# A change to a kernel

A Trainium2 kernel in raw Bass. Each change is traced through the code before it is run; then its result is given, and at the end why.

## The inputs

From the reference program:

~~~python
kernel_name = 'mk_vit_tower_postln_d1_tok_img1024_r4_6b3ebd'
~~~

The reference program's inputs, by name, type and shape:

~~~text
x: float32 [16, 3, 96, 96]
L0_tok_W_lin: float32 [256, 768]
L0_tok_b_lin: float32 [256]
L0_tok_class_token: float32 [1, 1, 256]
L0_tok_position_embeddings: float32 [1, 37, 256]
L0_attn_Wq: float32 [256, 1024]
L0_attn_Wk: float32 [256, 1024]
L0_attn_Wv: float32 [256, 512]
L0_attn_Wa: float32 [256, 8]
L0_attn_Wb: float32 [256, 8]
L0_attn_Wg: float32 [256, 512]
L0_attn_Wo: float32 [512, 256]
L0_attn_A_log: float32 [8]
L0_attn_dt_bias: float32 [8]
L0_attn_conv_q: float32 [1024, 4]
L0_attn_conv_k: float32 [1024, 4]
L0_attn_conv_v: float32 [512, 4]
L0_attn_o_norm_w: float32 [64]
L0_ffn_weight_q: int8 [256, 256]
L0_ffn_weight_scale: float32 [256]
L0_ffn_bias: float32 [256]
~~~

## The kernel

This version passes the check below. Parts that the changes do not touch are left out, as marked.

~~~python
from contextlib import ExitStack
import numpy as np
import concourse.bass as bass
from concourse import mybir
F32 = mybir.dt.float32
BF16 = mybir.dt.bfloat16
I8 = mybir.dt.int8
I32 = mybir.dt.int32
ALU = mybir.AluOpType
ACT = mybir.ActivationFunctionType
AX = mybir.AxisListType
P = 128
NSEQ, T, TP = 16, 37, 40
NT = NSEQ * TP
SPT = 3
TT = SPT * TP
NTILE = -(-NSEQ // SPT)
NTP = NTILE * TT
D = 256
DC = D // P
NF = 6
NPATCH = T - 1
H, KD, VD = 8, 128, 64
NPAIR = H // 2
KS = 4
BL = 10
NB = TP // BL
HSEQ = NSEQ // 2
HTOK = HSEQ * T
HALF = SPT * TT
EPS_NORM2 = 1e-12
EPS_RMS = 1e-5
EPS_LN = 1e-5
EPS_Q = 1e-6
MAGIC = 12582912.0
NR = (BL - 1) * (BL - 1)
TRI = 2 * BL
C_ID = 0
C_IDB = C_ID + P
C_ME = C_IDB + NT
C_MD = C_ME + NT
C_BO = C_MD + NT
C_LOC = C_BO + TT
C_TI = C_LOC + BL
C_END = C_TI + 2 * NTILE * BL
PART = 32
KPART = 2 * PART + H
LN_STEPS = 2 * SPT + 1
Q_STEPS = SPT + 2
def tiles_of(half):
    return [(n, min(TT, NT - n * TT), (n - half * SPT) * TT) for n in range(half * SPT, (half + 1) * SPT)]
ZEROED = 2 + 2 * 5 + 2 + 4 + 4
def first(pair):
    return isinstance(pair, int) and pair == 0
def last(pair):
    return isinstance(pair, int) and pair == NPAIR - 1
def rows_of(n):
    return min(TT, NT - n * TT)
def vit_layer(nc, xT, wlin, wq, wk, wv, wg, wab, wo, pos, vecs, taps, adt, onw, consts, sels, wffn, fvec, out):
    with ExitStack() as ctx:
        def sb(name, shape, dt=F32):
            return ctx.enter_context(nc.sbuf_tensor(name, shape, dt))
        def bank(name, dt=F32):
            return ctx.enter_context(nc.psum_tensor(name, [P, 2048 // mybir.dt.size(dt)], dt))
        def sem(name):
            return ctx.enter_context(nc.semaphore(name))
# ... lines 67 to 79 left out
        wo_sb = sb("wo_sb", [P, NPAIR, D])
# ... lines 81 to 84 left out
        hT = sb("hT", [P, DC, NTP])
# ... lines 86 to 96 left out
        parts = sb("parts", [KPART, NT], BF16)
        sel32 = sb("sel32", [KPART, H * TT])
        sel = sb("sel", [KPART, H * TT], BF16)
        XPW = KS - 1 + NT
        xp = [sb(f"xp{c}", [P, XPW]) for c in range(5)]
        conv = [sb(f"conv{c}", [P, NT]) for c in range(5)]
        kqv = [sb(n, [P, NTP]) for n in ("kTa", "kTb", "qTa", "qTb", "vT")]
        kT, qT, vT = kqv[0:2], kqv[2:4], kqv[4]
        qsq = [sb(f"qsq{h}", [P, NTP]) for h in range(2)]
        gate = sb("gate", [TT, NTILE, 2 * VD])
        n2 = sb("n2", [TT, 2 * NTILE])
        n2r = sb("n2r", [TT, 2 * NTILE])
        rk2 = sb("rk2", [TT, 2 * NTILE])
        cs = sb("cs", [TT, 2 * NTILE])
        eq = sb("eq", [TT, NPAIR * 2 * NTILE])
        kn = sb("kn", [TT, 2 * NTILE])
        half_c = sb("half_c", [TT, 2 * NTILE])
        mhalf_c = sb("mhalf_c", [TT, 2 * NTILE])
        dec = [sb(f"dec{h}", [TT, NT]) for h in range(2)]
        Xf = [sb(f"Xf{h}", [TT, NT]) for h in range(2)]
        Xd = [sb(f"Xd{h}", [TT, NTP]) for h in range(2)]
        EMs = sb("EMs", [TT, 2, 2, NTP])
        EM = [EMs[:, h, :, :] for h in range(2)]
# ... lines 120 to 128 left out
        ZP = [ZPs[:, h, :, :, :] for h in range(2)]
        R = sb("R", [TT, NTILE, 2, VD])
# ... lines 131 to 137 left out
        OT = sb("OT", [P, NPAIR * NTP])
# ... lines 139 to 141 left out
        def tiles_in(flat, j=0):
            return flat[0:TT, j * NTILE * D:(j + 1) * NTILE * D].rearrange("p (n d) -> p n d", d=D)
# ... lines 144 to 163 left out
        ident = cst[:, C_ID:C_ID + P]
# ... lines 165 to 171 left out
        PA = [bank("PA0"), bank("PA1")]
        PS = [bank("PS0"), bank("PS1")]
        PR = ctx.enter_context(nc.psum_tensor("PR", [P, 2, 512], F32))
        PRF = PR[:, :, :].rearrange("p b n -> p (b n)")
        PQ = NTILE * NR
        PYV = ctx.enter_context(nc.psum_tensor("PYV", [P, 2, 512], F32))
        PY = [PYV[:, 0, :], PYV[:, 1, :]]
        def in_group(banks, n):
            i = n % SPT
            return banks[i // 2][0:TT, (i % 2) * D:(i % 2 + 1) * D]
        PX = [in_group(PA, n) if n < SPT else in_group((PR[:, 0, :], PR[:, 1, :]), n) for n in range(NTILE)]
        PF = [in_group(PY, n) for n in range(NTILE)]
        PQT = [PS[n // SPT][:, :].bitcast(BF16)[:, (n % SPT) * DC * TT:(n % SPT + 1) * DC * TT]
# ... lines 185 to 215 left out
        scores_read = sem("scores_read")
# ... lines 217 to 227 left out
        zp_copied = sem("zp_copied")
# ... lines 229 to 231 left out
        gate_silu = sem("gate_silu")
        osq_done = sem("osq_done")
        o_step = sem("o_step")
        og_made = sem("og_made")
        onrm_made = sem("onrm_made")
        ogn_made = sem("ogn_made")
        otrans_done = sem("otrans_done")
        ot_copied = sem("ot_copied")
        wo_ready = sem("wo_ready")
# ... lines 241 to 261 left out
        def _(sp):
# ... lines 263 to 267 left out
            with sp.Fori(1, NPAIR) as q:
                sp.wait_ge(proj_done, q * 10 - 10 + 4)
                sp.dma_start(wk_sb[:, :, :], wk[bass.ds(q, 1)].rearrange("a p c n -> (a p) c n")).then_inc(wk_loaded, 16)
                sp.wait_ge(proj_done, q * 10 - 10 + 8)
                sp.dma_start(wq_sb[:, :, :], wq[bass.ds(q, 1)].rearrange("a p c n -> (a p) c n")).then_inc(wq_loaded, 16)
                sp.wait_ge(proj_done, q * 10)
                sp.dma_start(wv_sb[:, :, :], wv[bass.ds(q, 1)].rearrange("a p c n -> (a p) c n")).then_inc(wv_loaded, 16)
            tiled = out[0:NT // TT * TT, :].rearrange("(n p) d -> p n d", p=TT)
            sp.wait_ge(res_made, SPT)
# ... lines 277 to 283 left out
        def _(gp):
            gp.memset(hT[:, :, :], 0.0).then_inc(zeroed, 1)
            gp.memset(OT[:, :].rearrange("p (k t) -> p k t", t=NTP)[:, :, NT:], 0.0).then_inc(zeroed, 1)
            for c in range(5):
                gp.memset(xp[c][:, :], 0.0).then_inc(zeroed, 1)
# ... lines 289 to 300 left out
            def off_diagonal(h, v):
                gp.wait_ge(scores_read, v * 8 + 2 * h + 2)
                gp.tensor_tensor(EM[h][:, 0, 0:NT], Xf[h][:, :], mask_e, ALU.mult).then_inc(et_made, 1)
            def k_norm(v):
                gp.wait_ge(blk_step, v * 6 + 3)
                gp.tensor_tensor(kn[:, :], n2[:, :], half_c[:, :], ALU.pow).then_inc(kn_made, 1)
            def o_scale(h, u):
                gp.wait_ge(o_step, u * 4 + 2 * h + 2)
                gp.tensor_tensor(onrm[h][:, :], omean[h][:, :], mhalf_c[:, 0:NTILE], ALU.pow).then_inc(onrm_made, 1)
                gp.wait_ge(onrm_made, u * 2 + h + 1)
                gp.wait_ge(og_made, u * 2 + h + 1)
                gp.tensor_tensor(ogn[:, :, h, :], og[h][:, :, :],
                                 onrm[h][:, :].unsqueeze(2).broadcast_to([TT, NTILE, VD]),
                                 ALU.mult).then_inc(ogn_made, 1)
            def body(u, v):
                if v is not None:
                    off_diagonal(0, v)
                    off_diagonal(1, v)
                    k_norm(v)
                if u is not None:
                    o_scale(0, u)
                    o_scale(1, u)
# ... lines 323 to 327 left out
            def deviation(g, norm):
                step, rs, made = ((ln1_step, rs1, rs1_made), (ln2_step, rs2, rs2_made))[norm]
                gp.wait_ge(step, (g + 1) * LN_STEPS)
                gp.tensor_tensor(rs[:, g * SPT:(g + 1) * SPT], ve[:, norm, g * SPT:(g + 1) * SPT],
                                 mhalf_c[:, 0:SPT], ALU.pow).then_inc(made, 1)
            def with_bias(n):
                gp.wait_ge(h1_made, n + 1)
                gp.tensor_tensor(h1b[:, n, :], h1[:, n, :], fv_sb[:, 1, :], ALU.add).then_inc(h1b_made, 1)
# ... lines 336 to 342 left out
        def _(act):
# ... lines 344 to 351 left out
            act.dma_start(wv_sb[:, :, :], wv[0]).then_inc(wv_loaded, 16)
            act.dma_start(wo_sb[:, :, :], wo).then_inc(tail_loaded, 16)
            act.dma_start(wf8[:, :], wffn).then_inc(tail_loaded, 16)
            act.dma_start(fv_sb[:, :, :], fvec.unsqueeze(0).broadcast_to([TT, 2, D])).then_inc(tail_loaded, 16)
            act.dma_start(onw_sb[:, :], onw).then_inc(tail_loaded, 16)
            def copy_xp(c, half, w):
                act.wait_ge(proj_done, w * 10 + 2 * c + half + 1)
                if not first(w):
                    act.wait_ge(conv_tap[c], w * 3)
                dst = xp[c][:, KS - 1:XPW].rearrange("p (n t) -> p n t", t=TP)
                act.activation(dst[:, half * HSEQ:(half + 1) * HSEQ, 0:T],
                               PA[half][:, 0:HTOK].rearrange("p (n t) -> p n t", t=T),
                               ACT.Copy).then_inc(xp_copied, 1)
            def tap0(c, w):
                act.wait_ge(xp_copied, w * 10 + 2 * c + 2)
                if not first(w):
                    act.wait_ge(silu_done[c], w)
                act.activation(conv[c][:, 0:NT], xp[c][:, 0:NT], ACT.Copy,
                               scale=tap_sb[:, bass.ds(w * (5 * KS) + c * KS, 1)]).then_inc(conv0_made[c], 1)
            def silu(c, w):
                act.wait_ge(conv_tap[c], w * 3 + 3)
                if not first(w):
                    if c < 4:
                        act.wait_ge(scores_done, w * 8 - 2 + 2 * (c % 2))
                    else:
                        act.wait_ge(vtrans_done, w * 2)
                act.activation(kqv[c][:, 0:NT], conv[c][:, 0:NT], ACT.Silu).then_inc(silu_done[c], 1)
            def square_q(h, v):
                act.wait_ge(silu_done[2 + h], v + 1)
                if not first(v):
                    act.wait_ge(qnorm_done, v)
                act.activation(qsq[h][:, 0:NT], qT[h][:, 0:NT], ACT.Square).then_inc(sq_done, 1)
            def gate_half(half, u):
                act.wait_ge(gate_done, u * 2 + half + 1)
                if last(u):
                    act.wait_ge(og_made, u * 2)
                act.activation(gate[:, half * SPT:(half + 1) * SPT, :],
                               PA[half][0:TT, 0:SPT * 2 * VD].rearrange("p (n v) -> p n v", v=2 * VD),
                               ACT.Silu).then_inc(gate_silu, 1)
            def copy_zp(h, j, u):
                act.wait_ge(zp_done, u * 6 + 3 * h + j + 1)
                act.activation(ZP[h][:, 2 * j:2 * j + 2, :, :].rearrange("p n m t -> p (n m t)"),
                               PS[(3 * h + j) % 2][0:TT, 0:4 * TT], ACT.Copy).then_inc(zp_copied, 1)
            def square_o(h, u):
                act.wait_ge(solve_done, u * 8 + 6 + h + 1)
                act.activation(osq[h][:, :, :].rearrange("p n v -> p (n v)"), PY[h][0:TT, 0:NTILE * VD],
                               ACT.Square).then_inc(osq_done, 1)
            def copy_ot(half, u):
                act.wait_ge(otrans_done, u * 2 + half + 1)
                n = HALF if half == 0 else NT - HALF
                act.activation(OT[:, bass.ds(u * NTP + half * HALF, n)], (PS if last(u) else PA)[half][:, 0:n],
                               ACT.Copy).then_inc(ot_copied, 1)
            act.wait_ge(small_loaded, 16 * 5)
            act.activation(expA[:, :], adt_sb[:, 0:1], ACT.Exp).then_inc(alpha_act, 1)
            act.wait_ge(zeroed, ZEROED)
            copy_xp(0, 0, 0)
            copy_xp(0, 1, 0)
            tap0(0, 0)
            act.wait_ge(alphaz_done, 2)
            for j in range(2):
# ... lines 412 to 435 left out
            def body(u, v, w):
                U, V, W = u is not None, v is not None, w is not None
                if W: copy_xp(0, 0, w)
                if U: copy_zp(0, 0, u)
                if U: copy_zp(0, 1, u)
                if W: copy_xp(0, 1, w)
                if U: copy_zp(0, 2, u)
                if U: copy_zp(1, 0, u)
                if V: silu(2, v)
                if U: copy_zp(1, 1, u)
                if U: copy_zp(1, 2, u)
                if U and not W: gate_half(0, u)
                if U and not W: gate_half(1, u)
                if V: square_q(0, v)
                if W: tap0(0, w)
                if V: silu(3, v)
                if W: copy_xp(1, 0, w)
                if V: square_q(1, v)
                if W: copy_xp(1, 1, w)
                if V: silu(4, v)
                if W: tap0(1, w)
                if W: copy_xp(2, 0, w)
                if W: copy_xp(2, 1, w)
                if W: tap0(2, w)
                if U: square_o(0, u)
                if U: square_o(1, u)
                if U and W: gate_half(0, u)
                if U and W: gate_half(1, u)
                if W: silu(0, w)
                if W: copy_xp(3, 0, w)
                if W: copy_xp(3, 1, w)
                if W: tap0(3, w)
                if W: silu(1, w)
                if W: copy_xp(4, 0, w)
                if W: copy_xp(4, 1, w)
                if U and not W: gate_half(0, v)
                if U and not W: gate_half(1, v)
                if U: copy_ot(0, u)
                if U: copy_ot(1, u)
                if W: tap0(4, w)
            body(None, 0, 1)
            with act.Fori(0, NPAIR - 2) as p:
                body(p, p + 1, p + 2)
            body(NPAIR - 2, NPAIR - 1, None)
            for h in range(2):
                for j in range(3):
# ... lines 482 to 485 left out
            copy_ot(1, NPAIR - 1)
            def norm1(n):
                act.wait_ge(nm1_made, n // SPT + 1)
                act.activation(h1[:, n, :], PX[n], ACT.Identity, bias=nm1[:, n:n + 1],
                               scale=rs1[:, n:n + 1]).then_inc(h1_made, 1)
            def rounded(n):
                act.wait_ge(q_step, (n // SPT + 1) * Q_STEPS)
                act.activation(hr[:, n, :], h1[:, n, :], ACT.Copy, bias=MAGIC, scale=rqs[:, n:n + 1]).then_inc(hr_made, 1)
            def integers(n):
                act.wait_ge(hr_made, n + 1)
                act.activation(hq[:, n, :], hr[:, n, :], ACT.Copy, bias=-MAGIC).then_inc(hq_made, 1)
            def norm2(n):
                act.wait_ge(nmr_made, n // SPT + 1)
                act.activation(res[:, n, :], x2[:, n, :], ACT.Identity, bias=nmr[:, n:n + 1],
                               scale=rs2[:, n:n + 1]).then_inc(res_made, 1)
            for n in range(SPT):
                norm1(n)
            for g in range(2):
                t = g * SPT
                rounded(t)
                rounded(t + 1)
                integers(t)
                rounded(t + 2)
                integers(t + 1)
                integers(t + 2)
                if g == 0:
                    for n in range(SPT, NTILE):
                        norm1(n)
            for n in range(NTILE):
                norm2(n)
        @block.vector
        def _(dve):
            dve.wait_ge(small_loaded, 16 * 5)
            for m in range(DC):
                dve.tensor_scalar(posb[:, m, :], pos_sb[:, m, 1:T], vec_sb[:, 0, m:m + 1], None, ALU.add).then_inc(h_step, 1)
            dve.tensor_tensor(clsp[:, :], vec_sb[:, 1, :], pos_sb[:, :, 0], ALU.add).then_inc(h_step, 1)
            dve.wait_ge(zeroed, ZEROED)
            dve.wait_ge(h_step, 3)
            hv = hT[:, :, 0:NT].rearrange("p c (n t) -> p c n t", t=TP)
            for m in range(DC):
                dve.tensor_copy(hv[:, m, :, 0], clsp[:, m:m + 1].broadcast_to([P, NSEQ])).then_inc(h_step, 1)
# ... lines 527 to 535 left out
            def tap(c, j, w):
                if j == 1:
                    dve.wait_ge(conv0_made[c], w + 1)
                else:
                    dve.wait_ge(conv_tap[c], w * 3 + j - 1)
                dve.scalar_tensor_tensor(conv[c][:, 0:NT], xp[c][:, j:j + NT],
                                         tap_sb[:, bass.ds(w * (5 * KS) + c * KS + j, 1)],
                                         conv[c][:, 0:NT], ALU.mult, ALU.add).then_inc(conv_tap[c], 1)
            def taps(c, w):
                for j in range(1, KS):
                    tap(c, j, w)
            dve.wait_ge(alpha_act, 1)
            dve.tensor_scalar(negA[:, :], expA[:, :], -1.0, None, ALU.mult).then_inc(alpha_dve, 1)
            dve.wait_ge(alpha_act, 3)
            for j in range(2):
# ... lines 551 to 556 left out
            dve.wait_ge(beta_dve, 2)
            dve.tensor_scalar(beta[:, :, :].rearrange("p n h -> p (n h)"), rbeta[:, :], 2.0, None, ALU.mult).then_inc(beta_dve, 1)
            taps(0, 0)
            dve.wait_ge(alpha_act, 5)
# ... lines 561 to 577 left out
            def scan(h, v):
                dve.wait_ge(spread_a_done, v * 2 + h + 1)
                if not first(v):
                    dve.wait_ge(scores_read, v * 8)
                dve.tensor_tensor_scan(dec[h][:, :], PRF[0:TT, 0:NT], idb, 0.0,
                                       ALU.mult, ALU.add).then_inc(decay_scanned, 1)
            def a_half(h, half, v):
                n = HALF if half == 0 else NT - HALF
                k = 2 * h + half
                dve.wait_ge(decay_scanned, v * 2 + h + 1)
                dve.wait_ge(scores_done, v * 8 + k + 1)
                dve.tensor_tensor(Xf[h][:, half * HALF:half * HALF + n], PS[k % 2][0:TT, 0:n],
                                  dec[h][:, half * HALF:half * HALF + n], ALU.mult).then_inc(scores_read, 1)
            def own_block(h, v):
                dve.wait_ge(scores_read, v * 8 + 2 * h + 2)
                dve.tensor_tensor(Xd[h][:, 0:NT], Xf[h][:, :], mask_d, ALU.mult).then_inc(xd_made, 1)
            def gather(h, v):
                dve.wait_ge(xd_made, v * 2 + h + 1)
                dve.tensor_reduce(xg[:, h, :, :], Xd[h][:, :].rearrange("p (n b m) -> p n m b", b=SPT * NB, m=BL),
                                  AX.X, ALU.add).then_inc(xg_made, 1)
            def m_half(h, half, v):
                n = HALF if half == 0 else NT - HALF
                k = 4 + 2 * h + half
                dve.wait_ge(scores_done, v * 8 + k + 1)
                dve.tensor_tensor(EM[h][:, 1, half * HALF:half * HALF + n], PS[k % 2][0:TT, 0:n],
                                  dec[h][:, half * HALF:half * HALF + n], ALU.mult).then_inc(scores_read, 1)
            def block_scales(v):
                b = v * 6
                dve.wait_ge(xg_made, v * 2 + 2)
                dve.tensor_tensor(xgd[:, :, :], xg[:, :, :, :].rearrange("p h n m -> p (h n) m"),
                                  place.unsqueeze(1).broadcast_to([TT, 2 * NTILE, BL]), ALU.mult).then_inc(blk_step, 1)
                dve.wait_ge(blk_step, b + 1)
                dve.tensor_reduce(n2r[:, :], xgd[:, :, :], AX.X, ALU.add).then_inc(blk_step, 1)
# ... lines 611 to 615 left out
                dve.tensor_tensor(cs[:, :].rearrange("p (h n) -> p h n", h=2), rk2[:, :].rearrange("p (h n) -> p h n", h=2),
                                  beta[:, :, bass.ds(v * 2, 2)].rearrange("p n h -> p h n"), ALU.mult).then_inc(blk_step, 1)
                dve.wait_ge(blk_step, b + 5)
                dve.tensor_tensor(xgc[:, :, :, :].rearrange("p h n m -> p (h n) m"),
                                  xg[:, :, :, :].rearrange("p h n m -> p (h n) m"),
                                  cs[:, :].unsqueeze(2).broadcast_to([TT, 2 * NTILE, BL]), ALU.mult).then_inc(blk_step, 1)
            def q_norm(v):
                dve.wait_ge(qnorm_done, v + 1)
                dve.tensor_scalar(eq[:, bass.ds(v * (2 * NTILE), 2 * NTILE)], PR[0:TT, 1, PQ:PQ + 2 * NTILE],
                                  EPS_NORM2, EPS_RMS, ALU.max, ALU.mult).then_inc(eq_made, 1)
            def spread(h, v):
                dve.wait_ge(blk_step, v * 6 + 6)
                dve.tensor_tensor(spr[h][:, :].rearrange("p (n m u) -> p n m u", m=BL - 1, u=BL - 1),
                                  xgc[:, h, :, 1:BL].unsqueeze(3).broadcast_to([TT, NTILE, BL - 1, BL - 1]),
                                  place[:, 0:BL - 1].unsqueeze(1).unsqueeze(1).broadcast_to([TT, NTILE, BL - 1, BL - 1]),
                                  ALU.mult).then_inc(spread_made, 1)
            def sub_start(v):
                if not first(v):
                    dve.wait_ge(t0_made, v * 2)
                dve.tensor_copy(tri[:, :, :, :].rearrange("p h n u -> p (h n u)"), tri_init).then_inc(tri_step, 1)
            def sub_product(m, v):
                entries = PR[0:TT, :, 0:NTILE * NR].rearrange("p h (n m u) -> p h n m u", m=BL - 1, u=BL - 1)[:, :, :, m - 1, 0:m]
                dve.wait_ge(rep_done, v * 2 + 2)
                dve.wait_ge(tri_step, v * TRI + 2 * (BL - m) - 1)
                dve.tensor_tensor(tmp[:, :, :, 0:m], entries, tri[:, :, :, m:m + 1].broadcast_to([TT, 2, NTILE, m]),
                                  ALU.mult).then_inc(tri_step, 1)
            def sub_difference(m, v):
                dve.wait_ge(tri_step, v * TRI + 2 * (BL - m))
                dve.tensor_tensor(tri[:, :, :, 0:m], tri[:, :, :, 0:m], tmp[:, :, :, 0:m], ALU.subtract).then_inc(tri_step, 1)
            def sub_end(v):
                dve.wait_ge(tri_step, v * TRI + TRI - 1)
                dve.tensor_tensor(tric[:, :, :, :].rearrange("p h n u -> p (h n) u"),
                                  tri[:, :, :, :].rearrange("p h n u -> p (h n) u"),
                                  cs[:, :].unsqueeze(2).broadcast_to([TT, 2 * NTILE, BL]), ALU.mult).then_inc(tri_step, 1)
            def expand(h, v):
                if h == 0:
                    dve.wait_ge(tri_step, v * TRI + TRI)
                dve.tensor_tensor(T0[h][:, :].rearrange("p (n b u) -> p n b u", b=SPT * NB, u=BL),
                                  tric[:, h, :, :].unsqueeze(2).broadcast_to([TT, NTILE, SPT * NB, BL]),
                                  block_ones.rearrange("p (b u) -> p b u", u=BL).unsqueeze(1).broadcast_to(
                                      [TT, NTILE, SPT * NB, BL]), ALU.mult).then_inc(t0_made, 1)
            def rhs(half, v):
                if half == 0:
                    dve.wait_ge(kn_made, v + 1)
                    if not first(v):
                        dve.wait_ge(y_made, v * 6)
                dve.wait_ge(vtrans_done, v * 2 + half + 1)
                for h in range(2):
                    src = PA[half][0:TT, 0:SPT * 2 * VD].rearrange("p (n h v) -> p n h v", h=2, v=VD)[:, :, h, :]
                    dve.tensor_tensor(R[:, half * SPT:(half + 1) * SPT, h, :], src,
                                      kn[:, h * NTILE + half * SPT:h * NTILE + (half + 1) * SPT].unsqueeze(2)
                                      .broadcast_to([TT, SPT, VD]), ALU.mult).then_inc(r_made, 1)
            def y_round(h, j, u):
                dve.wait_ge(solve_done, u * 8 + 2 * j + h + 1)
                dve.tensor_tensor(y[h][:, :, :], R[:, :, h, :],
                                  PY[h][0:TT, 0:NTILE * VD].rearrange("p (n v) -> p n v", v=VD),
                                  ALU.subtract).then_inc(y_made, 1)
            def o_gate(h, u):
                dve.wait_ge(osq_done, u * 2 + h + 1)
                dve.wait_ge(gate_silu, u * 2 + 2)
                dve.tensor_tensor(og[h][:, :, :], PY[h][0:TT, 0:NTILE * VD].rearrange("p (n v) -> p n v", v=VD),
                                  gate[:, :, h * VD:(h + 1) * VD], ALU.mult).then_inc(og_made, 1)
            def o_norm(h, u):
                dve.wait_ge(osq_done, u * 2 + h + 1)
                dve.tensor_reduce(osum[h][:, :], osq[h][:, :, :], AX.X, ALU.add).then_inc(o_step, 1)
                dve.wait_ge(o_step, u * 4 + 2 * h + 1)
                dve.scalar_tensor_tensor(omean[h][:, :], osum[h][:, :], 1.0 / VD,
                                         eq[:, bass.ds(u * (2 * NTILE) + h * NTILE, NTILE)],
                                         ALU.mult, ALU.add).then_inc(o_step, 1)
            dve.wait_ge(cst_loaded, 16)
            def body(u, v, w):
                U, V, W = u is not None, v is not None, w is not None
                if V: scan(0, v)
                if V: tap(3, 1, v)
                if V: scan(1, v)
                if V: tap(4, 1, v)
                if V: tap(3, 2, v)
                if V: tap(4, 2, v)
                if V: tap(3, 3, v)
                if U: y_round(0, 0, u)
                if V: tap(4, 3, v)
                if V: a_half(0, 0, v)
                if V: a_half(0, 1, v)
                if U: y_round(1, 0, u)
                if V: own_block(0, v)
                if V: a_half(1, 0, v)
                if V: a_half(1, 1, v)
                if U: y_round(0, 1, u)
                if V: gather(0, v)
                if V: own_block(1, v)
                if U: y_round(1, 1, u)
                if V: m_half(0, 0, v)
                if V: m_half(0, 1, v)
                if V: gather(1, v)
                if U: y_round(0, 2, u)
                if V: block_scales(v)
                if U: y_round(1, 2, u)
                if V: m_half(1, 0, v)
                if V: spread(0, v)
                if V: q_norm(v)
                if V: spread(1, v)
                if V: m_half(1, 1, v)
                if V: rhs(0, v)
                if V: rhs(1, v)
                if V: sub_start(v)
                if W: taps(0, w)
                for m in range(BL - 1, 0, -1):
                    if V: sub_product(m, v)
                    if W and m % 3 == 0: tap(1, 4 - m // 3, w)
                    if V: sub_difference(m, v)
                    if U and m == 8: o_norm(0, u)
                    if U and m == 7: o_norm(1, u)
                    if U and m == 6: o_gate(0, u)
                    if U and m == 5: o_gate(1, u)
                if V: sub_end(v)
                if W: tap(2, 1, w)
                if V: expand(0, v)
                if W: tap(2, 2, w)
                if V: expand(1, v)
                if W: tap(2, 3, w)
# ... lines 736 to 738 left out
            dve.wait_ge(tail_loaded, 16 * 4)
            dve.tensor_scalar(wo_sb[:, :, :], wo_sb[:, :, :], onw_sb[:, 0:1], None, ALU.mult).then_inc(wo_ready, 1)
            dve.tensor_copy(wf[:, :, :].rearrange("p c n -> p (c n)"), wf8[:, :].bitcast(I8)).then_inc(wo_ready, 1)
            dve.tensor_copy(idb16[:, :], ident).then_inc(wo_ready, 1)
            body(NPAIR - 2, NPAIR - 1, None)
            for j in range(NB - 1):
# ... lines 745 to 749 left out
            def group(g):
                return range(g * SPT, (g + 1) * SPT)
            def bank_full(n):
                return n + 2 if n % SPT == 0 else n + 1
            def moments(g, norm, step):
                st, mv = ((st1, mv1), (st2, mv2))[norm]
                for i, n in enumerate(group(g)):
                    dve.wait_ge(step, g * LN_STEPS + i + 1)
                    dve.bn_aggr(mv[:, n, :], st[:, n, :]).then_inc(step, 1)
                dve.wait_ge(step, g * LN_STEPS + 2 * SPT)
                dve.tensor_scalar(ve[:, norm, g * SPT:(g + 1) * SPT], mv[:, g * SPT:(g + 1) * SPT, 1],
                                  EPS_LN, None, ALU.add).then_inc(step, 1)
            def stats(g):
                for n in group(g):
                    dve.wait_ge(x1_done, bank_full(n))
                    dve.bn_stats(st1[:, n, :], PX[n]).then_inc(ln1_step, 1)
                moments(g, 0, ln1_step)
            def centre(g, mv, rs, nm, made, done):
                t = slice(g * SPT, (g + 1) * SPT)
                dve.wait_ge(made, g + 1)
                dve.scalar_tensor_tensor(nm[:, t], mv[:, t, 0], -1.0, rs[:, t], ALU.mult, ALU.mult).then_inc(done, 1)
            def q_scale(g):
                t = slice(g * SPT, (g + 1) * SPT)
                for n in group(g):
                    dve.wait_ge(h1_made, n + 1)
                    dve.tensor_reduce(amax[:, n:n + 1], h1[:, n, :], AX.X, ALU.max, apply_absolute_value=True).then_inc(q_step, 1)
                dve.wait_ge(q_step, g * Q_STEPS + SPT)
                dve.tensor_scalar(qs[:, t], amax[:, t], EPS_Q, 1.0 / 127.0, ALU.max, ALU.mult).then_inc(q_step, 1)
                dve.wait_ge(q_step, g * Q_STEPS + SPT + 1)
                dve.reciprocal(rqs[:, t], qs[:, t]).then_inc(q_step, 1)
            def clip(g):
                for n in group(g):
                    dve.wait_ge(qT_done, (g + 1) * SPT)
                    dve.tensor_scalar(hqT[:, n, :, :], PQT[n], -128.0, 127.0, ALU.max, ALU.min).then_inc(hqT_made, 1)
            def ln2(g):
                for n in group(g):
                    dve.wait_ge(ffn_done, bank_full(n))
                    dve.scalar_tensor_tensor(f2[:, n, :], PF[n], qs[:, n:n + 1], fv_sb[:, 0, :],
                                             ALU.mult, ALU.mult).then_inc(ffn_step, 1)
                for i, n in enumerate(group(g)):
                    dve.wait_ge(ffn_step, g * 2 * SPT + i + 1)
                    dve.wait_ge(h1b_made, n + 1)
                    dve.tensor_tensor(x2[:, n, :], f2[:, n, :], h1b[:, n, :], ALU.add).then_inc(ffn_step, 1)
                for i, n in enumerate(group(g)):
                    dve.wait_ge(ffn_step, g * 2 * SPT + SPT + i + 1)
                    dve.bn_stats(st2[:, n, :], x2[:, n, :]).then_inc(ln2_step, 1)
                moments(g, 1, ln2_step)
            stats(0)
            stats(1)
            centre(0, mv1, rs1, nm1, rs1_made, nm1_made)
            centre(1, mv1, rs1, nm1, rs1_made, nm1_made)
            q_scale(0)
            clip(0)
            q_scale(1)
            ln2(0)
            clip(1)
            centre(0, mv2, rs2, nmr, rs2_made, nmr_made)
            ln2(1)
            centre(1, mv2, rs2, nmr, rs2_made, nmr_made)
        @block.tensor
        def _(pe):
            for j in range(NF):
                pe.wait_ge(patch_loaded[j], 32)
                for m in range(DC):
                    for half in range(2):
                        n = HSEQ * NPATCH
                        mm = pe.matmul((PA, PS)[m][half][:, 0:n], wlin_sb[:, j, m * P:(m + 1) * P],
                                       x_sb[:, j, half * n:(half + 1) * n], start=(j == 0), stop=(j == NF - 1))
            mm.then_inc(patch_done, 1)
            w_of = ((wk_sb, 0), (wk_sb, 1), (wq_sb, 0), (wq_sb, 1), (wv_sb, 0))
            landed = (wk_loaded, wk_loaded, wq_loaded, wq_loaded, wv_loaded)
            read = [None, None]
            def take(half, sem, value):
                if read[half] is not None:
                    pe.wait_ge(*read[half])
                read[half] = (sem, value)
            def project(c, half, w):
                if half == 0:
                    pe.wait_ge(landed[c], w * 16 + 16)
                wt, h = w_of[c]
                take(half, xp_copied, w * 10 + 2 * c + half + 1)
                for k in range(DC):
                    mm = pe.matmul(PA[half][:, 0:HTOK], wt[:, k, h * KD:(h + 1) * KD],
                                   hT[:, k, 0:NT].rearrange("p (n t) -> p n t", t=TP)[:, half * HSEQ:(half + 1) * HSEQ, 0:T],
                                   start=(k == 0), stop=(k == DC - 1))
                mm.then_inc(proj_done, 1)
            def gates(half, u):
                take(half, gate_silu, u * 2 + half + 1)
                for i, (n, _, _) in enumerate(tiles_of(half)):
                    for k in range(DC):
                        mm = pe.matmul(PA[half][0:TT, i * 2 * VD:(i + 1) * 2 * VD], hT[:, k, n * TT:(n + 1) * TT],
                                       wg_sb[:, bass.ds((u * DC + k) * (2 * VD), 2 * VD)], start=(k == 0), stop=(k == DC - 1))
                mm.then_inc(gate_done, 1)
            pe.wait_ge(small_loaded, 16 * 5)
            pe.wait_ge(h_step, 9)
            project(0, 0, 0)
            project(0, 1, 0)
            for j in range(2):
                for c in range(DC):
                    mm = pe.matmul(PY[j][0:H, 0:NT // 2], wab_sb[:, c, 0:H], hT[:, c, j * NT // 2:(j + 1) * NT // 2],
                                   start=(c == 0), stop=(c == DC - 1))
                mm.then_inc(alphaz_done, 1)
            for n in range(NTILE):
                for c in range(DC):
                    mm = pe.matmul(PRF[0:TT, n * H:(n + 1) * H], hT[:, c, n * TT:(n + 1) * TT], wab_sb[:, c, H:2 * H],
                                   start=(c == 0), stop=(c == DC - 1))
            mm.then_inc(beta_done, 1)
            for c in range(1, 5):
                project(c, 0, 0)
# ... lines 859 to 863 left out
            def spread_alpha(h, v):
                if h == 0:
                    if not first(v):
                        pe.wait_ge(tri_step, v * TRI)
                else:
                    pe.wait_ge(decay_scanned, v * 2 + 1)
                for a, b in ((0, 512), (512, NT)):
                    mm = pe.matmul(PRF[0:TT, a:b], sel[:, bass.ds((v * 2 + h) * TT, TT)], parts[:, a:b], start=True, stop=True)
                mm.then_inc(spread_a_done, 1)
            def q_norm(v):
                pe.wait_ge(sq_done, v * 2 + 2)
                pe.wait_ge(decay_scanned, v * 2 + 2)
                for h in range(2):
                    for n in range(NTILE):
                        k = PQ + h * NTILE + n
                        mm = pe.matmul(PR[0:TT, 1, k:k + 1], qsq[h][:, n * TT:(n + 1) * TT], ones[:, :], start=True, stop=True)
                mm.then_inc(qnorm_done, 1)
            def v_trans(half, v):
                pe.wait_ge(silu_done[4], v + 1)
                take(half, r_made, v * 4 + 2 * half + 2)
                for i, (n, _, _) in enumerate(tiles_of(half)):
                    mm = pe.transpose(PA[half][0:TT, i * P:(i + 1) * P], vT[:, n * TT:(n + 1) * TT], ident)
                mm.then_inc(vtrans_done, 1)
            def scores(k, v, u):
                q, h, half = k // 4, (k // 2) % 2, k % 2
                if k >= 2:
                    pe.wait_ge(scores_read, v * 8 + k - 1)
                elif u is not None:
                    pe.wait_ge(zp_copied, u * 6 + 5 + k)
                if half == 0:
                    pe.wait_ge(silu_done[2 * q + h], v + 1)
                    if q:
                        pe.wait_ge(silu_done[h], v + 1)
                for n, cols, off in tiles_of(half):
                    mm = pe.matmul(PS[k % 2][0:TT, off:off + cols], kT[h][:, n * TT:(n + 1) * TT],
                                   (kT, qT)[q][h][:, n * TT:n * TT + cols], start=True, stop=True)
                mm.then_inc(scores_done, 1)
            def replicate(h, v):
                pe.wait_ge(spread_made, v * 2 + h + 1)
                if h == 1:
                    pe.wait_ge(eq_made, v + 1)
                pe.matmul(PR[0:TT, h, 0:NTILE * NR], block_ones, spr[h][:, :], start=True, stop=True).then_inc(rep_done, 1)
            def zp(h, j, u):
                i = 3 * h + j
                if j == 0:
                    pe.wait_ge(t0_made, u * 2 + h + 1)
                    pe.wait_ge(et_made, u * 2 + h + 1)
                if i < 2:
                    pe.wait_ge(scores_read, u * 8 + 8)
                else:
                    pe.wait_ge(zp_copied, u * 6 + i - 1)
                for n in (2 * j, 2 * j + 1):
                    mm = pe.matmul(PS[i % 2][0:TT, (n % 2) * 2 * TT:(n % 2 + 1) * 2 * TT], T0[h][:, n * TT:(n + 1) * TT],
                                   EM[h][:, :, n * TT:(n + 1) * TT], start=True, stop=True)
                mm.then_inc(zp_done, 1)
            def solve(h, j, u):
                if j == 0:
                    pe.wait_ge(zp_copied, u * 6 + 3 * h + 3)
                    pe.wait_ge(r_made, u * 4 + 4)
                else:
                    pe.wait_ge(y_made, u * 6 + 2 * (j - 1) + h + 1)
                for n in range(NTILE):
                    mm = pe.matmul(PY[h][0:TT, n * VD:(n + 1) * VD], ZP[h][:, n, 1 if j == NB - 1 else 0, :],
                                   y[h][:, n, :] if j else R[:, n, h, :], start=True, stop=True)
                mm.then_inc(solve_done, 1)
            def o_trans(half, u):
                pe.wait_ge(ogn_made, u * 2 + 2)
                if last(u):
                    pe.wait_ge(zp_copied, u * 6 + 6)
                else:
                    take(half, ot_copied, u * 2 + half + 1)
                for n, cols, off in tiles_of(half):
                    mm = pe.transpose((PS if last(u) else PA)[half][:, off:off + cols],
                                      ogn[0:cols, n, :, :].rearrange("p h v -> p (h v)"), cst[0:cols, C_ID:C_ID + cols])
                mm.then_inc(otrans_done, 1)
            def body(u, v, w):
                U, V, W = u is not None, v is not None, w is not None
                if V: spread_alpha(0, v)
                if W: project(0, 0, w)
                if U: zp(0, 0, u)
                if V: spread_alpha(1, v)
                if U: zp(0, 1, u)
                if W: project(0, 1, w)
                if U: zp(0, 2, u)
                if U: zp(1, 0, u)
                if U: solve(0, 0, u)
                if U: zp(1, 1, u)
                if U: zp(1, 2, u)
                if U and not W: gates(0, u)
                if U and not W: gates(1, u)
                if W: project(1, 0, w)
                if V: scores(0, v, u)
                if V: scores(1, v, u)
                if U: solve(1, 0, u)
                if V: scores(2, v, u)
                if U: solve(0, 1, u)
                if V: scores(3, v, u)
                if W: project(1, 1, w)
                if U: solve(1, 1, u)
                if V: scores(4, v, u)
                if V: scores(5, v, u)
                if W: project(2, 0, w)
                if U: solve(0, 2, u)
                if V: scores(6, v, u)
                if W: project(2, 1, w)
                if U: solve(1, 2, u)
                if V: q_norm(v)
                if V: scores(7, v, u)
                if V: v_trans(0, v)
                if V: v_trans(1, v)
                if U and not W: gates(0, v)
                if U and not W: gates(1, v)
                if U: solve(0, 3, u)
                if V: replicate(0, v)
                if V: replicate(1, v)
                if U: solve(1, 3, u)
                if U and W: gates(0, u)
                if U and W: gates(1, u)
                if W: project(3, 0, w)
                if W: project(3, 1, w)
                if W: project(4, 0, w)
                if W: project(4, 1, w)
                if U: o_trans(0, u)
                if U: o_trans(1, u)
            body(None, 0, 1)
            with pe.Fori(0, NPAIR - 2) as p:
                read[:] = [(conv0_made[4], p + 2), (conv0_made[4], p + 2)]
                body(p, p + 1, p + 2)
            read[:] = [(conv0_made[4], NPAIR), (conv0_made[4], NPAIR)]
            body(NPAIR - 2, NPAIR - 1, None)
            pe.wait_ge(wo_ready, 3)
            def attn_out(n, pairs):
                if 0 in pairs:
                    for c in range(DC):
                        pe.matmul(PX[n][:, c * P:(c + 1) * P], hT[:, c, n * TT:(n + 1) * TT], ident,
                                  start=(c == 0 and n % SPT % 2 == 0), stop=False)
                for k in pairs:
                    mm = pe.matmul(PX[n], OT[:, k * NTP + n * TT:k * NTP + (n + 1) * TT], wo_sb[:, k, :],
                                   start=False, stop=(k == NPAIR - 1 and n % SPT != 0))
                return mm
            early = range(NPAIR - 1)
            u = NPAIR - 1
            zp(0, 0, u)
            zp(0, 1, u)
            pe.wait_ge(ot_copied, 2 * u)
            attn_out(0, early)
            zp(0, 2, u)
            zp(1, 0, u)
            solve(0, 0, u)
            zp(1, 1, u)
            zp(1, 2, u)
            attn_out(1, early)
            for j in range(NB - 1):
                solve(1, j, u)
                solve(0, j + 1, u)
            solve(1, NB - 1, u)
            for n in range(2, NTILE):
                attn_out(n, early)
            o_trans(0, u)
            o_trans(1, u)
            for n in range(NTILE):
                pe.wait_ge(ot_copied, 2 * u + n // SPT + 1)
                attn_out(n, (u,)).then_inc(x1_done, 1)
            def q_trans(n):
                pe.wait_ge(hq_made, n + 1)
                for c in range(DC):
                    mm = pe.transpose(PQT[n][:, c, :], hq[:, n, c * P:(c + 1) * P], idb16[0:TT, 0:TT])
                mm.then_inc(qT_done, 1)
            def ffn(n):
                pe.wait_ge(hqT_made, n + 1)
                if n >= SPT:
                    pe.wait_ge(ffn_step, SPT)
                for c in range(DC):
                    mm = pe.matmul(PF[n], hqT[:, n, c, :], wf[:, c, :], start=(c == 0), stop=(c == DC - 1))
                mm.then_inc(ffn_done, 1)
            for g in range(2):
                for n in range(g * SPT, (g + 1) * SPT):
# ... lines 1041 to 1043 left out
def constants():
# ... lines 1045 to 1049 left out
    c[0:TT, C_IDB:C_IDB + NT] = np.tile(np.eye(TT), (1, NTILE))[:, 0:NT]
    c[0:TT, C_ME:C_ME + NT] = np.tile(~own, (1, NTILE))[:, 0:NT]
    c[0:TT, C_MD:C_MD + NT] = np.tile(own, (1, NTILE))[:, 0:NT]
    c[0:TT, C_BO:C_BO + TT] = own
    c[0:TT, C_LOC:C_LOC + BL] = loc[:, None] == np.arange(BL)[None]
    c[0:TT, C_TI:C_TI + 2 * NTILE * BL] = np.tile(loc[:, None] == np.arange(BL)[None], (1, 2 * NTILE))
    return c
def selectors():
    c = np.zeros((KPART, H * TT), np.float32)
    for j in range(3):
        c[j * PART:j * PART + H] = np.repeat(np.eye(H), TT, axis=1)
    return c
def by_pair(w, width):
    return w.reshape(DC, P, NPAIR, width).transpose(2, 1, 0, 3)
def kernel(**inputs):
# ... lines 1065 to 1091 left out
    args = [nc.dram_tensor(k, v.shape, mybir.dt.from_np(v.dtype), kind="ExternalInput").ap() for k, v in arrays.items()]
    out = nc.dram_tensor("out_slots", (NT, D), F32, kind="ExternalOutput").ap()
# ... lines 1094 to 1097 left out
~~~

## The check

Each version is built for the chip and then run in the instruction-level simulator with its race detector on. The run must end, and the outputs must be finite and agree with the reference within bounds. A version can fail by a data race, a semaphore race, a deadlock, NaN or inf, wrong values, a read of memory that it has not written, or a refusal by the build. The simulator fills memory that was never written with NaN and refuses most reads of bytes that still belong to an earlier tile. The race detector takes semaphore waits and drains, with what follows from them, as order. Queue order serves between TensorE's matmuls and transposes, except in the row-tile case below; on another engine it does not order a compute instruction's write after an earlier compute instruction's read, whatever the distance. It also counts as data races, when nothing orders them, two engines on one PSUM bank and 32-partition quadrant, reads included; two matmuls from different row tiles of one tiling mode into one bank and quadrant; and two Pool instructions in which different Q7 cores both read or both write the same 16 partitions, the cores being counted from each operand's start partition. A wait on an engine's compute instruction covers its earlier compute instructions. Most reads of SBUF or PSUM bytes last written under another tensor's name are refused, padding included.

## Change 1, to the kernel above

~~~diff
--- before.py
+++ after.py
@@ -54,6 +54,8 @@
     return isinstance(pair, int) and pair == 0
 def last(pair):
     return isinstance(pair, int) and pair == NPAIR - 1
+def late(pair):
+    return isinstance(pair, int) and pair >= NPAIR - 2
 def rows_of(n):
     return min(TT, NT - n * TT)
 def vit_layer(nc, xT, wlin, wq, wk, wv, wg, wab, wo, pos, vecs, taps, adt, onw, consts, sels, wffn, fvec, out):
@@ -103,7 +105,9 @@
         kqv = [sb(n, [P, NTP]) for n in ("kTa", "kTb", "qTa", "qTb", "vT")]
         kT, qT, vT = kqv[0:2], kqv[2:4], kqv[4]
         qsq = [sb(f"qsq{h}", [P, NTP]) for h in range(2)]
-        gate = sb("gate", [TT, NTILE, 2 * VD])
+        gates_sb = [sb(f"gate{j}", [TT, NTILE, 2 * VD]) for j in range(2)]
+        def gate_of(pair):
+            return gates_sb[last(pair)]
         n2 = sb("n2", [TT, 2 * NTILE])
         n2r = sb("n2r", [TT, 2 * NTILE])
         rk2 = sb("rk2", [TT, 2 * NTILE])
@@ -383,9 +387,7 @@
                 act.activation(qsq[h][:, 0:NT], qT[h][:, 0:NT], ACT.Square).then_inc(sq_done, 1)
             def gate_half(half, u):
                 act.wait_ge(gate_done, u * 2 + half + 1)
-                if last(u):
-                    act.wait_ge(og_made, u * 2)
-                act.activation(gate[:, half * SPT:(half + 1) * SPT, :],
+                act.activation(gate_of(u)[:, half * SPT:(half + 1) * SPT, :],
                                PA[half][0:TT, 0:SPT * 2 * VD].rearrange("p (n v) -> p n v", v=2 * VD),
                                ACT.Silu).then_inc(gate_silu, 1)
             def copy_zp(h, j, u):
@@ -399,7 +401,7 @@
             def copy_ot(half, u):
                 act.wait_ge(otrans_done, u * 2 + half + 1)
                 n = HALF if half == 0 else NT - HALF
-                act.activation(OT[:, bass.ds(u * NTP + half * HALF, n)], (PS if last(u) else PA)[half][:, 0:n],
+                act.activation(OT[:, bass.ds(u * NTP + half * HALF, n)], (PS if late(u) else PA)[half][:, 0:n],
                                ACT.Copy).then_inc(ot_copied, 1)
             act.wait_ge(small_loaded, 16 * 5)
             act.activation(expA[:, :], adt_sb[:, 0:1], ACT.Exp).then_inc(alpha_act, 1)
@@ -457,6 +459,8 @@
                 if W: copy_xp(2, 0, w)
                 if W: copy_xp(2, 1, w)
                 if W: tap0(2, w)
+                if U and not W: gate_half(0, v)
+                if U and not W: gate_half(1, v)
                 if U: square_o(0, u)
                 if U: square_o(1, u)
                 if U and W: gate_half(0, u)
@@ -468,8 +472,6 @@
                 if W: silu(1, w)
                 if W: copy_xp(4, 0, w)
                 if W: copy_xp(4, 1, w)
-                if U and not W: gate_half(0, v)
-                if U and not W: gate_half(1, v)
                 if U: copy_ot(0, u)
                 if U: copy_ot(1, u)
                 if W: tap0(4, w)
@@ -498,7 +500,7 @@
                 act.wait_ge(nmr_made, n // SPT + 1)
                 act.activation(res[:, n, :], x2[:, n, :], ACT.Identity, bias=nmr[:, n:n + 1],
                                scale=rs2[:, n:n + 1]).then_inc(res_made, 1)
-            for n in range(SPT):
+            for n in range(SPT + 2):
                 norm1(n)
             for g in range(2):
                 t = g * SPT
@@ -509,8 +511,7 @@
                 integers(t + 1)
                 integers(t + 2)
                 if g == 0:
-                    for n in range(SPT, NTILE):
-                        norm1(n)
+                    norm1(SPT + 2)
             for n in range(NTILE):
                 norm2(n)
         @block.vector
@@ -674,7 +675,7 @@
                 dve.wait_ge(osq_done, u * 2 + h + 1)
                 dve.wait_ge(gate_silu, u * 2 + 2)
                 dve.tensor_tensor(og[h][:, :, :], PY[h][0:TT, 0:NTILE * VD].rearrange("p (n v) -> p n v", v=VD),
-                                  gate[:, :, h * VD:(h + 1) * VD], ALU.mult).then_inc(og_made, 1)
+                                  gate_of(u)[:, :, h * VD:(h + 1) * VD], ALU.mult).then_inc(og_made, 1)
             def o_norm(h, u):
                 dve.wait_ge(osq_done, u * 2 + h + 1)
                 dve.tensor_reduce(osum[h][:, :], osq[h][:, :, :], AX.X, ALU.add).then_inc(o_step, 1)
@@ -781,11 +782,12 @@
                 for n in group(g):
                     dve.wait_ge(qT_done, (g + 1) * SPT)
                     dve.tensor_scalar(hqT[:, n, :, :], PQT[n], -128.0, 127.0, ALU.max, ALU.min).then_inc(hqT_made, 1)
-            def ln2(g):
+            def scaled(g):
                 for n in group(g):
                     dve.wait_ge(ffn_done, bank_full(n))
                     dve.scalar_tensor_tensor(f2[:, n, :], PF[n], qs[:, n:n + 1], fv_sb[:, 0, :],
                                              ALU.mult, ALU.mult).then_inc(ffn_step, 1)
+            def ln2(g):
                 for i, n in enumerate(group(g)):
                     dve.wait_ge(ffn_step, g * 2 * SPT + i + 1)
                     dve.wait_ge(h1b_made, n + 1)
@@ -801,9 +803,11 @@
             q_scale(0)
             clip(0)
             q_scale(1)
+            scaled(0)
             ln2(0)
             clip(1)
             centre(0, mv2, rs2, nmr, rs2_made, nmr_made)
+            scaled(1)
             ln2(1)
             centre(1, mv2, rs2, nmr, rs2_made, nmr_made)
         @block.tensor
@@ -928,14 +932,31 @@
                 mm.then_inc(solve_done, 1)
             def o_trans(half, u):
                 pe.wait_ge(ogn_made, u * 2 + 2)
-                if last(u):
-                    pe.wait_ge(zp_copied, u * 6 + 6)
+                if late(u):
+                    if last(u):
+                        pe.wait_ge(zp_copied, u * 6 + 6)
+                    else:
+                        pe.wait_ge(scores_read, (u + 2) * 8)
                 else:
                     take(half, ot_copied, u * 2 + half + 1)
                 for n, cols, off in tiles_of(half):
-                    mm = pe.transpose((PS if last(u) else PA)[half][:, off:off + cols],
+                    mm = pe.transpose((PS if late(u) else PA)[half][:, off:off + cols],
                                       ogn[0:cols, n, :, :].rearrange("p h v -> p (h v)"), cst[0:cols, C_ID:C_ID + cols])
                 mm.then_inc(otrans_done, 1)
+            def attn_out(n, pairs):
+                if 0 in pairs:
+                    for c in range(DC):
+                        pe.matmul(PX[n][:, c * P:(c + 1) * P], hT[:, c, n * TT:(n + 1) * TT], ident,
+                                  start=(c == 0 and n % SPT % 2 == 0), stop=False)
+                for k in pairs:
+                    mm = pe.matmul(PX[n], OT[:, k * NTP + n * TT:k * NTP + (n + 1) * TT], wo_sb[:, k, :],
+                                   start=False, stop=(k == NPAIR - 1 and n % SPT != 0))
+                return mm
+            def early_out():
+                pe.wait_ge(wo_ready, 3)
+                pe.wait_ge(gate_silu, 2 * NPAIR)
+                for n in range(SPT):
+                    attn_out(n, range(NPAIR - 2))
             def body(u, v, w):
                 U, V, W = u is not None, v is not None, w is not None
                 if V: spread_alpha(0, v)
@@ -971,14 +992,15 @@
                 if V: scores(7, v, u)
                 if V: v_trans(0, v)
                 if V: v_trans(1, v)
-                if U and not W: gates(0, v)
-                if U and not W: gates(1, v)
-                if U: solve(0, 3, u)
                 if V: replicate(0, v)
                 if V: replicate(1, v)
+                if U: solve(0, 3, u)
                 if U: solve(1, 3, u)
                 if U and W: gates(0, u)
                 if U and W: gates(1, u)
+                if U and not W: gates(0, v)
+                if U and not W: gates(1, v)
+                if U and not W: early_out()
                 if W: project(3, 0, w)
                 if W: project(3, 1, w)
                 if W: project(4, 0, w)
@@ -991,34 +1013,24 @@
                 body(p, p + 1, p + 2)
             read[:] = [(conv0_made[4], NPAIR), (conv0_made[4], NPAIR)]
             body(NPAIR - 2, NPAIR - 1, None)
-            pe.wait_ge(wo_ready, 3)
-            def attn_out(n, pairs):
-                if 0 in pairs:
-                    for c in range(DC):
-                        pe.matmul(PX[n][:, c * P:(c + 1) * P], hT[:, c, n * TT:(n + 1) * TT], ident,
-                                  start=(c == 0 and n % SPT % 2 == 0), stop=False)
-                for k in pairs:
-                    mm = pe.matmul(PX[n], OT[:, k * NTP + n * TT:k * NTP + (n + 1) * TT], wo_sb[:, k, :],
-                                   start=False, stop=(k == NPAIR - 1 and n % SPT != 0))
-                return mm
-            early = range(NPAIR - 1)
             u = NPAIR - 1
             zp(0, 0, u)
             zp(0, 1, u)
             pe.wait_ge(ot_copied, 2 * u)
-            attn_out(0, early)
+            for n in range(SPT):
+                attn_out(n, (u - 1,))
             zp(0, 2, u)
             zp(1, 0, u)
             solve(0, 0, u)
             zp(1, 1, u)
             zp(1, 2, u)
-            attn_out(1, early)
+            attn_out(SPT, range(u))
             for j in range(NB - 1):
                 solve(1, j, u)
                 solve(0, j + 1, u)
             solve(1, NB - 1, u)
-            for n in range(2, NTILE):
-                attn_out(n, early)
+            for n in range(SPT + 1, NTILE):
+                attn_out(n, range(u))
             o_trans(0, u)
             o_trans(1, u)
             for n in range(NTILE):
~~~

### Trace

1. The hunks, in the diff's order.
   - `late(pair)` is new: true for int pairs 2 and 3 (NPAIR = 4).
   - `gate` becomes `gates_sb[0..1]`, chosen by `last(pair)`.
   - `gate_half` loses its wait on `og_made` and writes `gate_of(u)`.
   - `copy_ot` reads PS instead of PA for late pairs.
   - ACT `gate_half(·, v)` moves ahead of `square_o` in the last body.
   - `norm1` is issued for n = 0..4 first, and n = 5 after group 0's rounding.
   - `o_gate` reads `gate_of(u)`.
   - `ln2` is split into `scaled` and `ln2`.
   - `o_trans` writes PS for late pairs; pair 2 waits `scores_read >= (u + 2) * 8`.
   - `attn_out` moves up, and `early_out` is new (banks PA0, PA1).
   - PE `gates(·, v)` moves after the last solves, and `early_out` follows it.
   - The tail's `attn_out` calls are regrouped.

2. Gate buffers. With a loop value for u, `last` gives False, so slot 0 is used. Pair 2 also uses slot 0 and pair 3 uses slot 1. Does the removed wait leave `gate1` exposed? Its only writers are the two `gate_half(·, 3)` calls, and its only readers are `o_gate(·, 3)`, which wait `gate_silu >= 8`. Slot 0 at pair 2 is rewritten after `o_gate(·, 1)`: ACT's `copy_ot(0, 1)` earlier waited `otrans_done`, which follows `ogn_made` and so `og_made`. The growth is 6*128*4 = 3072 bytes per partition; the total cannot be formed from the printed lines.

3. PE and ACT order in body(2, 3, None), checked for a cycle. PE: v_trans(·,3), replicate, solve(0,3,2), solve(1,3,2), gates(0,3), gates(1,3), early_out, o_trans(·,2). `gates(half, 3)` waits `r_made` 14 and 16, from `rhs(·, 3)` on DVE. Those stand after `y_round(1, 2, 2)`, which needs only `solve(1, 2, 2)`, issued before. ACT: silu(4,3), gate_half(0,3), gate_half(1,3) (wait `gate_done` 7 and 8), then square_o(·,2), whose solves precede the gates on PE. DVE `o_norm` and `o_gate` at m = 8..5 wait `osq_done` 5, 6 and `gate_silu` 6. `replicate` needs `spread_made` 8 and `eq_made` 4, both earlier on DVE than the substitution. No cycle appears.

4. `early_out`. It waits `wo_ready` 3, given by DVE before this body, and `gate_silu` 8, given by `gate_half(1, 3)`. It writes PX[0], PX[1] in PA0 and PX[2] in PA1. In this body the earlier readers of PA are `rhs` (ordered through `r_made`) and the gate activations (ordered through `gate_silu` 8). It reads OT for pairs 0 and 1; the writes by `copy_ot(·, 0)` and `copy_ot(·, 1)` stand earlier on ACT than the instruction giving `gate_silu` 8, and a wait on an engine's compute instruction covers its earlier compute instructions. That closes the OT reads.

5. Accumulation bits. `start` is true for c = 0 at n = 0 (PA0) and n = 2 (PA1). PX[1] starts without it on columns whose bits the n = 0 start cleared. By the Trainium skill's PSUM page, a first matmul that finds its bit clear overwrites, so PX[1] is sound. Between `early_out` and the tail's `attn_out(n, (2,))`, nothing else writes PA, since o_trans(·,2) now goes to PS. The sums continue correctly. PX[3] starts PR's bank 0 with n % 3 = 0, after `zp(1, 0, 3)` has waited `t0_made` 8, which follows every `sub_product` read of PR.

6. `o_trans(half, 2)` into PS. Previous contents are scores(6,3) in PS0 and scores(7,3) in PS1, read by `m_half(1, ·, 3)`. The wait is `scores_read >= 32`. Each pair gives four `a_half` and four `m_half` increments, so pair 3 ends at exactly 32. The write is ordered after those reads.

7. Who next writes PS after `o_trans(·, 2)`, and does that write wait for `copy_ot(·, 2)`? The next PE instructions, in the tail with u = 3, are
   `zp(0, 0, u)`, `zp(0, 1, u)`, `pe.wait_ge(ot_copied, 2 * u)`.
   `zp(0, 0, 3)` has i = 0 and writes `PS[0][0:TT, 0:480]`. Its waits are `t0_made >= 7`, `et_made >= 7` and, from `if i < 2`, `scores_read >= 32`. `zp(0, 1, 3)` has i = 1, writes PS1 and waits only `scores_read >= 32`. The `ot_copied` wait for 6 stands after both.
   - `copy_ot(0, 2)` is an ACT read of `PS[0][:, 0:360]`, waiting `otrans_done` 5. `copy_ot(1, 2)` reads `PS[1][:, 0:280]`.

8. Does any of those waits carry the copies by another route? `t0_made` 7 comes from DVE `expand(0, 3)`. DVE's waits before it are on `tri_step`, `rep_done`, `osq_done`, `gate_silu` and others, whose ACT sources are all issued before `copy_ot(0, 2)`. No printed DVE line waits on `ot_copied`. `et_made` 7 is Pool's `off_diagonal(0, 3)`, which waits `scores_read` 26. `scores_read` 32 was already met before `o_trans` itself. `take` is not called in `zp`, and `ot_copied` is no longer put in `read` for pair 2. Nothing orders ACT's read before PE's write.

9. Why it was ordered before: o_trans(·, 2) went to PA, the tail's zp used PS, and `attn_out(0, early)` came after the `ot_copied` wait. The change moves the transposes into the banks that zp uses first, while zp's waits are the old ones. PE queue order puts zp after the transposes, but does not hold it for ACT's copy. Both a write after an unfinished read of the same bytes and a two-engine access to one bank and quadrant result. With the transposed data overwritten early, OT for pair 2 could also be wrong, but the race is the first report.

10. Remaining places. `norm1(3)` and `norm1(4)` wait `nm1_made` 2, from `centre(1, ...)` before `q_scale(0)` on DVE, so they close. `h1_made` still counts n in ascending order. `scaled(0)`, `ln2(0)`, `clip(1)`, ..., `scaled(1)`, `ln2(1)` is the old order exactly. The tail covers each PX[n] with pairs 0..3 once: n < 3 by (0,1), (2), (3); n >= 3 by range(3), (3).

11. Weighing. The deadlock, flag and gate questions close. The open fault is PE's `zp(0, 0, 3)` writing PS0, and `zp(0, 1, 3)` writing PS1, with no order against `copy_ot(0, 2)` and `copy_ot(1, 2)` on ACT. No schedule supplies that order through a semaphore, so a detector working from waits is expected to report it. The forecast is a data race on PSUM.

Verdict before the run: it fails with a data race (chance of passing: 3 in 100).

### Result

The version failed with a data race.

~~~text
PsumBankConflict: PSUM bank conflict (core 0): PE WRITE(PS0) and the earlier Activation READ(PS0) both use PSUM bank 2, partitions 0-31, and nothing orders them: the earlier instruction is Activation instruction #145 and engine PE is only synchronized with Activation instructions through #144.
Prior Instruction I-583 : ACT Activation wait:S[otrans_done]>=5 out=[dt.float32@OT_set+1440:[[2880, 128], [1, 360]]] in=[dt.float32@PS0_set:[[512, 128], [1, 360]], 0, 1, 0] func=ActivationFunctionType.Copy  update:S[ot_copied]++1
Current Instruction I-2291 :  PE Matmult wait:S[scores_read]>=32 out=[dt.float32@PS0_set:[[512, 120], [1, 240]]] in=[dt.float32@EMs_set:[[2880, 120], [720, 2], [1, 120]], dt.float32@T00_set:[[720, 120], [1, 120]]] start_tensor_calc=True stop_tensor_calc=True tile_size=(128, 128) tile_position=(0, 0) 
~~~

## Trying a fix

Steps 7 and 8 found it. Activation #145, `I-583`, waiting `otrans_done` 5, is `copy_ot(0, 2)`; `I-2291`, waiting `scores_read` 32, is `zp(0, 0, 3)`. PE knows Activation only through #144. Waits inside `zp` for `ot_copied` 5 and 6 protect PS0 and PS1 respectively.

~~~diff
--- before.py
+++ after.py
@@ -915,4 +915,6 @@
                 if i < 2:
                     pe.wait_ge(scores_read, u * 8 + 8)
+                    if last(u):
+                        pe.wait_ge(ot_copied, 2 * u - 1 + i)
                 else:
                     pe.wait_ge(zp_copied, u * 6 + i - 1)
~~~

For u = 3 the new waits are 5 before PS0 and 6 before PS1, exactly the increments of `copy_ot(0, 2)` and `copy_ot(1, 2)`. Both copies need only transposes that PE issued earlier, and they stand before the last pair's `copy_zp`, so no cycle arises. No memory is added. The remaining risk is a second fault in the regrouped tail, where some lines are left out; the printed waits there close. Chance of passing: 90 in 100.

The patched version passed the check.

The run confirms that the two waits cure the race in the simulator and that the regrouped tail passes; the patched version was not run on a chip. It gives up PE's freedom to start `zp(0, 0, 3)` and `zp(0, 1, 3)` before their bank's copy. The tail's wait for `2 * u` is now redundant. The forecast's place for the last `copy_zp` calls is a guess at left-out ACT lines.

## Why change 1 failed

The check, like the Trainium skill's PSUM page, asks for an order between two engines on one bank and quadrant. By that page an actual overlap on the chip raises `PSUM_COLLISION` and mostly gives readers wrong data. Before the change pair 2's transposes used PA, which was rewritten only after the tail's `ot_copied` wait. An early `zp` would also overwrite transposes not yet copied (not run).

The trace in hindsight. The trace's forecast was right, and steps 7 and 8 decided it. The same race on PS1, between `zp(0, 1, 3)` and `copy_ot(1, 2)`, is not in the message; it follows from the printed waits, and the patched version's wait for 6 covers it. That version's pass also settles, for the simulator, the doubts closed in steps 2 to 6 and 10 on gate slots, deadlock, accumulation bits and tail order. The space total that step 2 left open fits, since the version builds and runs.

To carry over. When a change moves an output into another PSUM bank, find the accesses before and after it in that bank, reads included, and check that those by another engine in the same quadrant are ordered with the new writer and the new reader, by their own waits or by what follows from earlier ones. A wait placed for the old bank may stand too late.
